# A change to a kernel

A Trainium2 kernel in raw Bass. Each change is traced through the code before it is run; then its result is given, and at the end why.

## The inputs

From the reference program:

~~~python
kernel_name = 'mk_adaln_ffn_d2_seqx_r8_36c87a'
~~~

The reference program's inputs, by name, type and shape:

~~~text
x: float32 [128, 32, 256]
itok_B_0_7: int32 [128]
L0_cond_weights: float32 [8, 32, 32]
L0_ffn_Wg: float32 [256, 4]
L0_ffn_bg: float32 [4]
L0_ffn_W1: float32 [4, 256, 1024]
L0_ffn_W2: float32 [4, 1024, 256]
L1_cond_Wg: float32 [256, 1024]
L1_cond_Wu: float32 [256, 1024]
L1_cond_Wd: float32 [1024, 256]
L1_cond_Ag: float32 [8, 256, 16]
L1_cond_Bg: float32 [8, 16, 1024]
L1_cond_Au: float32 [8, 256, 16]
L1_cond_Bu: float32 [8, 16, 1024]
L1_cond_Ad: float32 [8, 1024, 16]
L1_cond_Bd: float32 [8, 16, 256]
L1_ffn_weight: float32 [256, 256]
L1_ffn_scale_weight: float32 [256]
L1_ffn_bias: float32 [256]
~~~

## The kernel

This version passes the check below. Parts that the changes do not touch are left out, as marked.

~~~python
import concourse.bass as bass
from concourse import mybir
from contextlib import ExitStack
import numpy as np
P = 128
# ... lines 6 to 11 stand in the diff
BT = 512
GB = BT // P
NB0, NB1 = E * CAP // BT, TOK // BT
NAD = 8
C = 2
SB = BT // 32
# ... lines 18 to 20 left out
SEARCH_STEPS, SEARCH_BITS = 10, 3
HIGH_STEPS, LOW_BITS = 5, 15
CAND = 2 ** SEARCH_BITS - 1
SUMS = 4
RANK = 16
PAIR = 2
ROWB = 2 * HID
ROWP = D + E
# ... lines 29 to 31 left out
F2_COLS = {"cols": 9, "iota": P, "before": P, "restart": 2 * E * G, "behind": E * G, "gate_b": E,
           "scale": D, "out_bias": KD, "steps": HIGH_STEPS * CAND}
I_COLS = {"subj": G, "sample": TOK // 32}
def shape_constants():
# ... lines 36 to 38 left out
    return {
# ... lines 40 to 47 left out
        "steps": np.broadcast_to(np.concatenate([np.arange(1, CAND + 1) * 2.0 ** (SEARCH_BITS * (HIGH_STEPS - 1 - i))
                                                 for i in range(HIGH_STEPS)]).astype(np.float32), (P, CAND * HIGH_STEPS)),
        "behind": np.broadcast_to(np.repeat(np.arange(E - 1, -1, -1, dtype=np.float32), G), (P, E * G)),
    }
def adaln_moe_lora(nc, A, outT):
    f32, f32r, bf16 = mybir.dt.float32, mybir.dt.float32r, mybir.dt.bfloat16
    i32, u32, i16 = mybir.dt.int32, mybir.dt.uint32, mybir.dt.int16
    ALU, ACT, AX = mybir.AluOpType, mybir.ActivationFunctionType, mybir.AxisListType
# ... lines 56 to 60 left out
    with ctx:
        offset_of = {}
        cursor = [(nc.sbuf_base + 63) // 64 * 64]
        def sb(name, shape, dt):
            t = nc.alloc_sbuf_tensor_at(name, shape, dt, offset=cursor[0])
            offset_of[name] = cursor[0]
            cursor[0] += (int(np.prod(shape[1:])) * (2 if dt == bf16 else 4) + 31) // 32 * 32
            assert cursor[0] <= nc.sbuf_usable_end, (name, cursor[0])
            return t
        def two(name, shape):
            return sb(name + "_hi", shape, f32r), sb(name + "_lo", shape, f32r)
        def sem(name):
            return ctx.enter_context(nc.semaphore(name))
# ... lines 74 to 82 left out
        ident, iota, before, restart = vf["ident"], vf2["iota"], vf2["before"], vf2["restart"]
        cols, out_bias, gate_b, wf_scale = vf2["cols"], vf2["out_bias"], vf2["gate_b"], vf2["scale"]
# ... lines 85 to 87 left out
        steps = vf2["steps"].rearrange("p (i j) -> p i j", j=CAND)
# ... lines 89 to 129 left out
        w1, w2 = two("w1", [P, KD, HID]), two("w2", [P, KH, D])
        w1_raw, w2_raw = sb("w1_raw", [P, KD, HID], f32), sb("w2_raw", [P, KH, D], f32)
# ... lines 132 to 146 left out
        y_sb = [sb(f"y_sb{i}", [P, GB, D], f32) for i in range(2)]
        top_at = cursor[0]
        raw_wd, raw_bd = sb("raw_wd", [P, KH, D], f32), sb("raw_bd", [P, 1, D], f32)
# ... lines 150 to 152 left out
        bd_pair = [sb(f"bd_pair{i}", [P, 2, D], f32r) for i in range(2)]
# ... lines 154 to 156 left out
        wdT = sb("wdT", [P, KD, HID], f32)
# ... lines 158 to 170 left out
        goes_is, sample_id = sb("goes_is", [P, P], bf16), sb("sample_id", [P, P], bf16)
        pair_prod = sb("pair_prod", [P, NB1 * 2, NAD], f32)
        assert cursor[0] <= late_at
        cursor[0] = hid_at
        bdT = sb("bdT", [P, KD, P], f32)
# ... lines 176 to 194 stand in the diff
        before_b, ones_b = sb("before_b", [P, P], bf16), sb("ones_b", [P, P], bf16)
        score = sb("score", [P, E, G], f32)
        t_eg = [sb(f"t_eg{i}", [P, E, G], f32) for i in range(2)]
        above = sb("above", [P, E, 2, G], bf16)
# ... lines 199 to 201 left out
        thr_high, thr_bits = sb("thr_high", [P, E], i32), sb("thr_bits", [P, E], i32)
# ... lines 203 to 206 left out
        x1_first, x1T_first = sb("x1_first", [P, GB, D], f32), sb("x1T_first", [P, KD, BT], f32)
        first_id, slot_f = sb("first_id", [P, SB, 32], f32), sb("slot_f", [P, GB], f32)
        assert cursor[0] <= offset_of["xs1_hi"]
        cursor[0] = offset_of["w1_raw"]
        pick = sb("pick", [P, GB, BT], f32r)
        y_last = two("y_last", [P, GB, D])
        assert cursor[0] <= offset_of["pos_r"]
        cursor[0] = work_at
        x1_sb = [sb(f"x1_sb{i}", [P, GB, D], f32) for i in range(2)]
# ... lines 216 to 223 left out
        prod = [[sb(f"prod{j}_{i}", [P, BT], f32) for i in range(2)] for j in range(2)]
# ... lines 225 to 228 left out
        bank = [ctx.enter_context(nc.psum_tensor(f"bank{i}", [P, BT], f32)) for i in range(8)]
        def y_at(b, q):
            if b == NB0 - 1:
                return bank[4 + q][:, 0:D]
            return bank[2 + 2 * (b % 2) + q // 2][:, (q % 2) * D:(q % 2 + 1) * D]
# ... lines 234 to 238 left out
        fold_w_in, raw0_in, raw1_in, wg_in = sem("fold_w_in"), sem("raw0_in"), sem("raw1_in"), sem("wg_in")
        flat_out = sem("flat_out")
        x1_init, spare_out = sem("x1_init"), sem("spare_out")
        zeroed = sem("zeroed")
# ... lines 243 to 255 stand in the diff
        gathered, scattered = [sem(f"gathered{i}") for i in range(GB)], sem("scattered")
        up0, gelu0, hid0, down0 = sem("up0"), sem("gelu0"), sem("hid0"), sem("down0")
        xsT, xs_hi, xs_lo = sem("xsT"), sem("xs_hi"), sem("xs_lo")
        y_out = sem("y_out")
# ... lines 260 to 276 left out
        def pieces(t):
            n = max(1, 1024 // t.shape[2])
            return [slice(a, min(a + n, t.shape[1])) for a in range(0, t.shape[1], n)]
# ... lines 280 to 283 left out
        SPLITS1 = [*(p for r, w in ((wg_raw, wg), (wu_raw, wu)) for k in range(KD) for p in halves(r, *w, k)),
                   *rows_of(a_raw[:, 0:KD, :], *ag, KD), *rows_of(a_raw[:, KD:2 * KD, :], *au, KD),
                   *halves(b_raw[:, :, 0:HID], *bg, 0), *halves(b_raw[:, :, HID:2 * HID], *bu, 0),
                   *rows_of(raw_wd, *wd, 2), *rows_of(raw_bd, *bd, 1)]
# ... lines 288 to 301 stand in the diff
            n = BT // 2 if b in (0, NB0 - 1) else BT
            return b, s % KH, part, slice(part * n, (part + 1) * n), slice(0, n)
# ... lines 304 to 311 stand in the diff
        def last_stores(queue, side):
            t, n = NB1 - 1, SB // 4
            mine = [[(2 * j + side) * n + i for i in range(n)] for j in range(2)]
            to = [[queue.value_load(sample_at[0:1, t * SB + i:t * SB + i + 1], min_val=0, max_val=TOK // 32 - 1) for i in half]
                  for half in mine]
            for j in range(2):
                queue.wait_ge(out_ev, KD * (NB1 + j))
                for i, s_ in zip(mine[j], to[j]):
                    queue.dma_start(out_v[:, :, bass.ds(s_, 1), :], out_sb[1][:, :, i * 32:(i + 1) * 32].unsqueeze(2)
# ... lines 321 to 323 left out
        def _(sp):
# ... lines 325 to 332 left out
            for i in range(8):
                sp.dma_start(x_sb[:, i * GB:(i + 1) * GB, 0:D], x_v[:, i * GB:(i + 1) * GB, :]).then_inc(x_in[i], 16)
            sp.wait_ge(x_in[5], 16)
            def load_w1(e):
                sp.dma_start(w1_raw[:, :, :], A["L0_ffn_W1"][e].rearrange("(k p) n -> p k n", p=P)).then_inc(raw0_in, 16)
# ... lines 338 to 341 left out
            for dst, src in ((wfT, A["wfT"]), (wdT, A["wdT"]), (bdT, A["bdT"])):
                sp.dma_start(dst[:, :, :], src.rearrange("(k p) n -> p k n", p=P)).then_inc(fold_w_in, 16)
            sp.wait_ge(zeroed, 2)
            for rows, n in ((x1_rows, D), (flat_rows, ROWP)):
# ... lines 346 to 365 left out
            for e in range(1, E):
                if e == 1:
                    sp.wait_ge(lo0, LO_ALL)
# ... lines 369 to 379 left out
            for i, part in enumerate(b_all):
                sp.dma_start(b_rows[i * P:(i + 1) * P, :], part[:, 0, 0:ROWB].bitcast(f32)).then_inc(b_out, 16)
                sp.dma_start(bd_rows[i * P:(i + 1) * P, :], part[:, 0, ROWB:].bitcast(f32)).then_inc(b_out, 16)
            for t in range(NB1 - 1):
                sp.wait_ge(out_ev, KD * (t + 1))
                for i in range(SB):
                    s_ = sp.value_load(sample_at[0:1, t * SB + i:t * SB + i + 1], min_val=0, max_val=TOK // 32 - 1)
                    sp.dma_start(out_v[:, :, bass.ds(s_, 1), :], out_sb[t % 2][:, :, i * 32:(i + 1) * 32].unsqueeze(2)
# ... lines 388 to 392 left out
        def _(pool):
# ... lines 394 to 398 left out
            pool.tensor_copy(mix[96:128, :, 96:128], mix_row[96:128, :, :]).then_inc(mixed, 1)
# ... lines 400 to 410 left out
            def scatter(b):
                e, half = b // 2, b % 2
                if b:
                    pool.wait_ge(scattered, 16 * GB * b)
                for q in range(GB):
                    pool.wait_ge(y_out, GB * b + q + 1)
                    pool.indirect_dma_start(
# ... lines 418 to 423 stand in the diff
            for b in range(NB0):
                if b + 1 < NB0:
                    gather(b + 1)
                if b == 1:
# ... lines 428 to 474 left out
        def _(act):
# ... lines 476 to 482 left out
            for q in range(4):
                act.wait_ge(z_mm, q + 1)
                act.activation(zT[:, q, :], bank[q][:, 0:2 * P], ACT.Copy).then_inc(z_ev, 1)
            act.wait_ge(mix_rows, 1)
            act.wait_ge(zeroed, 3)
            for j in range(3):
                r = slice(32 * j, 32 * j + 32)
                act.activation(mix[r, :, r], mix_row[r, :, :], ACT.Copy).then_inc(mixed, 1)
# ... lines 491 to 493 left out
            for n in range(ITEMS - 1):
# ... lines 495 to 508 left out
                if n in (ROWS_FIRST + 3, ROWS_FIRST + 5):
# ... lines 510 to 512 left out
                    act.activation(w1[0][:, k, :], w1_raw[:, k, :], ACT.Copy).then_inc(hi0, 1)
                if n == G - 1:
                    act.wait_ge(raw0_in, 32)
                    for a in pieces(w2_raw):
                        act.activation(w2[0][:, a, :], w2_raw[:, a, :], ACT.Copy).then_inc(hi0, 1)
# ... lines 518 to 527 left out
            def slot_scales(b):
                act.activation(slot_p[:, b // 2, b % 2 * GB:(b % 2 + 1) * GB], xg[:, :, D + b // 2], ACT.Copy).then_inc(slot_in, 1)
# ... lines 530 to 547 left out
            def adapter_column(t, par, i):
                at_ = act.value_load(pair_at[0:1, bass.ds(2 * t + i, 1)], min_val=0, max_val=P - RANK)
# ... lines 550 to 557 left out
            act.activation(raw_bd[:, 0, :], bank[(ITEMS - 1) % 4][:, 0:D], ACT.Copy).then_inc(item_ev, 1)
            first_hi(1)
            for s in range(STEPS0):
                b, h, part, _, n = step0(s)
# ... lines 562 to 593 left out
                if b % 2 and b < NB0 - 1:
# ... lines 595 to 597 left out
                    act.activation(w1[0][:, :, hc], w1_raw[:, :, hc], ACT.Copy).then_inc(nw_hi, 1)
# ... lines 599 to 604 left out
            def adapter_columns(t, par, done):
                act.wait_ge(*done)
# ... lines 607 to 657 left out
        def _(dve):
            n_chain = 0
            def link(ins):
                nonlocal n_chain
                n_chain += 1
                ins.then_inc(chain, 1)
                dve.wait_ge(chain, n_chain)
            def over(ap, n):
                return ap.unsqueeze(len(ap.shape)).to_broadcast(list(ap.shape) + [n])
# ... lines 667 to 672 left out
            def z_masked(q):
                dve.wait_ge(z_tr, q + 1)
                src = bank[4 + q % 2][:, 0:2 * P].rearrange("p (g r) -> p g r", r=32)[:, :, 0:E]
                dve.tensor_tensor(z_own[:, :, q * G:(q + 1) * G].rearrange("p a (g e) -> p a g e", e=E),
                                  src.unsqueeze(1).to_broadcast([P, NAD, 8, E]),
                                  over(subj_mask[:, :, q * 8:(q + 1) * 8], E), ALU.mult).then_inc(z_in, 1)
# ... lines 679 to 687 left out
            dve.memset(ones_b[:, :], 1.0).then_inc(mix_rows, 1)
# ... lines 689 to 696 left out
            dve.wait_ge(logit_mm, 4)
            link(dve.tensor_tensor(logit[:, :, :].rearrange("p e g -> p g e"), bank[6][:, 0:P].rearrange("p (g e) -> p g e", e=E),
                                   gate_b.unsqueeze(1).to_broadcast([P, G, E]), ALU.add))
            def done(ins):
                nonlocal n_chain
                n_chain += 1
                ins.then_inc(chain, 1)
                return n_chain
# ... lines 705 to 710 left out
            dve.wait_ge(chain, i)
# ... lines 712 to 718 left out
            dve.wait_ge(chain, ge)
            ranked_ = rank_add(1)
            dve.wait_ge(chain, i)
            i = done(dve.tensor_tensor(m2[:, :], neg[:, :], rest_[:, :], ALU.max))
            dve.wait_ge(chain, ranked_)
            ranked_ = rank_subtract(1)
            dve.wait_ge(chain, i)
            i = done(dve.tensor_tensor(neg[:, :], m2[:, :], m1[:, :], ALU.subtract))
            dve.wait_ge(chain, ranked_)
            ranked_ = rank_add(2)
            dve.wait_ge(chain, i)
            i = done(dve.tensor_scalar(neg[:, :], neg[:, :], -87.0, None, ALU.max))
            dve.wait_ge(chain, ranked_)
            ranked_ = rank_subtract(2)
            dve.wait_ge(chain, i)
            i = done(dve.tensor_scalar(n_f[:, :], neg[:, :], LOG2E, MAGIC + 127.0, ALU.mult, ALU.add))
            dve.wait_ge(chain, ranked_)
            ranked_ = rank_add(3)
            dve.wait_ge(chain, i)
            i = done(dve.tensor_scalar(p1[:, :], n_f[:, :], -(MAGIC + 127.0), None, ALU.add))
            dve.tensor_scalar(n_i[:, :].bitcast(u32), n_f[:, :].bitcast(u32), 23, None, ALU.logical_shift_left)
            dve.wait_ge(chain, ranked_)
            ranked_ = rank_subtract(3)
            dve.wait_ge(chain, i)
            i = done(dve.scalar_tensor_tensor(r_[:, :], p1[:, :], -LN2_HI, neg[:, :], ALU.mult, ALU.add))
            dve.wait_ge(chain, ranked_)
            dve.tensor_scalar(unused[:, :, :], rank[:, :, :], 2.0, None, ALU.is_ge)
            dve.wait_ge(chain, i)
# ... lines 747 to 753 left out
            dve.scalar_tensor_tensor(t_eg[0][:, :, :], rank[:, :, :], 0.0,
                                     p1[:, :].unsqueeze(1).to_broadcast([P, E, G]), ALU.is_equal, ALU.mult)
            link(dve.tensor_tensor(p2[:, :], t_[:, :], p1[:, :], ALU.mult))
            link(dve.scalar_tensor_tensor(t_eg[1][:, :, :], rank[:, :, :], 1.0,
                                          p2[:, :].unsqueeze(1).to_broadcast([P, E, G]), ALU.is_equal, ALU.mult))
            dve.tensor_tensor(prob[:, :, :], t_eg[0][:, :, :], t_eg[1][:, :, :], ALU.add).then_inc(prob_in, 1)
            dve.wait_ge(prob_in, 1)
# ... lines 761 to 809 stand in the diff
                flat = lambda t: t[:, es, :, :].rearrange("p e a g -> p (e a g)")
                link(dve.tensor_tensor_scan(flat(incl), restart[:, 0:n * 2 * G], counts[:, 1, cs], 0.0, ALU.mult, ALU.add))
# ... lines 812 to 829 stand in the diff
                n = G // parts
                i = done(dve.tensor_tensor(onehot_q[:, g, :, :], pos_q[:, e, g, :].unsqueeze(2).to_broadcast([P, n, Q2, C]),
                                           iota_q[:, :, :].unsqueeze(1).to_broadcast([P, n, Q2, C]), ALU.is_equal))
                dve.tensor_tensor(onehot_r[:, g, :].rearrange("p g (r c) -> p g r c", c=C),
                                  pos_r[:, e, g, :].unsqueeze(2).to_broadcast([P, n, R2 // C, C]),
                                  iota_b[:, 0:R2].rearrange("p (r c) -> p r c", c=C).unsqueeze(1).to_broadcast([P, n, R2 // C, C]),
                                  ALU.is_equal)
                dve.wait_ge(chain, i)
                dve.tensor_tensor(slotted[:, g, :, :], onehot_q[:, g, :, :],
                                  vals[:, g, :].unsqueeze(2).to_broadcast([P, n, Q2, C]), ALU.mult).then_inc(route_in, 1)
            def route_read(e):
# ... lines 841 to 843 left out
                link(dve.scalar_tensor_tensor(route_t[:, 0, :], routed[:, :, 1], float(P), routed[:, :, 0], ALU.mult, ALU.add))
                dve.scalar_tensor_tensor(slot_row[:, e, :], route_t[:, 0, :], -1.0 * P, route_t[:, 1, :], ALU.add, ALU.add
                                         ).then_inc(route_out, 1)
            for part in range(4):
                route_make(0, part)
            route_read(0)
            def first_lo(c):
                dve.wait_ge(xs_hi, c + 1)
                hi, lo = (t[:, :, c * P:(c + 1) * P] for t in xs[0])
                dve.tensor_tensor(lo, bank[FIRST_BANKS[c]][:, 0:KD * P].rearrange("p (k n) -> p k n", k=KD), hi.bitcast(f32),
                                  ALU.subtract).then_inc(xs_lo, 1)
            def first_w2_lo(i):
                a = pieces(w2_raw)[i]
                dve.wait_ge(hi0, KD + i + 1)
                dve.tensor_tensor(w2[1][:, a, :], w2_raw[:, a, :], w2[0][:, a, :].bitcast(f32), ALU.subtract).then_inc(lo0, 1)
            def slots_lo(b, k, src):
                dve.wait_ge(xs_hi, parts_before(b) + k + 1)
                hi, lo = xs[b % 2]
                dve.tensor_tensor(lo[:, k, :], src[:, :], hi[:, k, :].bitcast(f32), ALU.subtract).then_inc(xs_lo, 1)
            n_new = 0
            def new_lo(lo, hi, r, done):
# ... lines 865 to 867 left out
                dve.tensor_tensor(lo, r, hi.bitcast(f32), ALU.subtract).then_inc(done, 1)
# ... lines 869 to 906 left out
            def sample_goes():
# ... lines 908 to 910 left out
                link(dve.tensor_reduce(goes_to[:, :], off_at[:, :], AX.X, ALU.add))
                link(dve.tensor_scalar(goes_to[:, :], goes_to[:, :], sample_rank[:, :], 1.0 / NAD, ALU.add, ALU.mult))
                link(dve.tensor_copy(sample_id[:, :], cols[:, 0:1].to_broadcast([P, P])))
                dve.tensor_scalar(goes_is[:, :], iota, goes_to[:, :], None, ALU.is_equal).then_inc(placed, 1)
            def pair_rows():
                link(dve.tensor_tensor(pair_prod[:, :, :], pair_is[:, :, :, :].rearrange("p t i a -> p (t i) a"),
                                       adapter_id.unsqueeze(1).to_broadcast([P, NB1 * 2, NAD]), ALU.mult))
                link(dve.tensor_reduce(pair_id[:, :, :].rearrange("p t i -> p (t i)"), pair_prod[:, :, :], AX.X, ALU.add))
                link(dve.tensor_scalar(pair_at[:, :], pair_id[:, :, :].rearrange("p t i -> p (t i)"), float(RANK), None, ALU.mult))
                link(dve.tensor_tensor(b_row_f[:, 0, :], pair_id[:, :, 1], pair_id[:, :, 0], ALU.subtract))
                link(dve.scalar_tensor_tensor(b_row_f[:, 1, :], b_row_f[:, 0, :], cols[:, 3:4], pair_id[:, :, 0], ALU.mult, ALU.add))
                dve.tensor_scalar(b_row[:, :], b_row_f[:, 1, :], float(RANK), cols[:, 5:6], ALU.mult, ALU.add)
                dve.tensor_scalar(bd_row[:, 0, 0:NB1 - 1], b_row_f[:, 1, 0:NB1 - 1], float(RANK), cols[:, 8:9], ALU.mult, ALU.add)
                for i in range(2):
                    last = dve.tensor_scalar(bd_row[:, i, NB1 - 1:], b_row_f[:, 1, NB1 - 1:], float(RANK), cols[:, 6 + i:7 + i],
# ... lines 926 to 928 left out
                link(dve.scalar_tensor_tensor(mask_t, iota[:, 0:SB].unsqueeze(1).to_broadcast([P, NB1, SB]), float(NAD),
                                              over(fill8[:, :], SB), ALU.mult, ALU.is_lt))
                dve.tensor_scalar(adapter_mask[:, :], adapter_mask[:, :], cols[:, 4:5], cols[:, 3:4], ALU.mult, ALU.add
                                  ).then_inc(packed_in, 1)
            def sample_rows():
                dve.wait_ge(ids_mm, 1)
                dve.tensor_copy(sample_at[:, :], bank[2][:, 0:P]).then_inc(ids_in, 1)
                for b4 in range(4):
                    r = slice(32 * b4, 32 * b4 + 32)
                    dve.tensor_scalar(x1_row[r, :], bank[2][r, 0:P].rearrange("p (j b) -> p j b", b=4)[:, :, b4], 32.0,
                                      cols[r, 2:3], ALU.mult, ALU.add).then_inc(ids_in, 1)
            def first_tokens():
                dve.wait_ge(ids_in, 5)
                dve.tensor_copy(slot_f[:, :], slot_row[:, E - 1, GB:2 * GB])
                link(dve.scalar_tensor_tensor(first_id[:, :, :], over(sample_at[:, 0:SB], 32), 32.0,
                                              iota[:, 0:32].unsqueeze(1).to_broadcast([P, SB, 32]), ALU.mult, ALU.add))
            def picked(q):
                dve.tensor_scalar(pick[:, q, :], first_id[:, :, :].rearrange("p s n -> p (s n)"), slot_f[:, q:q + 1], None,
                                  ALU.is_equal).then_inc(pick_in, 1)
            def last_lo(q):
# ... lines 949 to 955 stand in the diff
            first_w2_lo(1)
            for s in range(STEPS0):
                b, h, part, _, n = step0(s)
                hi, lo = hid[s % 4]
                dve.wait_ge(gelu0, s + 1)
                dve.tensor_tensor(lo[:, n], hf[s % 2][:, n], hi[:, n].bitcast(f32), ALU.subtract).then_inc(hid0, 1)
                if s in (1, 2):
# ... lines 963 to 968 stand in the diff
                    if h == 1:
                        dve.wait_ge(route_mm, b + 1)
                    route_make(b + 1, h - 1)
                if b < E - 1 and h == 7 and (b or part):
                    route_read(b + 1)
                if s in SPLIT_STEPS:
                    i = SPLIT_STEPS.index(s)
                    dve.wait_ge(hi1, i + 1)
                    dve.tensor_tensor(SPLITS1[i][2], SPLITS1[i][0], SPLITS1[i][1].bitcast(f32), ALU.subtract).then_inc(lo1, 1)
                if b % 2 and b < NB0 - 1:
                    hc = slice(h * P, (h + 1) * P)
                    new_lo(w1[1][:, :, hc], w1[0][:, :, hc], w1_raw[:, :, hc], w1_new)
# ... lines 981 to 986 left out
                if s in PLAN_STEPS:
                    i = PLAN_STEPS.index(s)
# ... lines 989 to 1005 left out
            def masked(dst, src, t, r=slice(None), at_=0, n=SB):
# ... lines 1007 to 1009 left out
            def x1_low(par, n, k, src):
                dve.wait_ge(x1_act, n)
                dve.tensor_tensor(x1s[par][1][:, k, :], src, x1s[par][0][:, k, :].bitcast(f32),
                                  ALU.subtract).then_inc(x1_lo, 1)
# ... lines 1014 to 1016 left out
            def first_u():
# ... lines 1018 to 1021 left out
                dve.tensor_tensor(ug[0][64:96, :], um[0:32, :], ug[0][0:32, :].bitcast(f32), ALU.subtract).then_inc(u_lo, 1)
                dve.tensor_copy(uu[0][0:32, :], um[32:64, :])
                dve.wait_ge(uu_hi, 1)
                dve.tensor_tensor(uu[0][64:96, :], um[32:64, :], uu[0][32:64, :].bitcast(f32), ALU.subtract).then_inc(uu_first, 1)
            def u_low(t, par):
                for j, u in enumerate((ug[par], uu[par])):
                    dve.wait_ge(u_hi, 2 * t + j)
                    dve.tensor_tensor(u[64:96, :], um[32 * j:32 * j + 32, :], u[32 * j:32 * j + 32, :].bitcast(f32),
                                      ALU.subtract).then_inc(u_lo, 1)
            def finish_v(t):
                dve.wait_ge(v_mm, t + 1)
                dve.tensor_copy(v_sum[32:64, :], bank[6][0:32, :]).then_inc(v_add, 1)
                for i in range(1, 4):
                    r, to = slice(32 * i, 32 * i + 32), slice(32 * i + 32, 32 * i + 64) if i < 3 else slice(0, 32)
                    dve.wait_ge(v_add, 4 * t + i)
                    dve.tensor_tensor(v_sum[to, :], bank[6][r, :], v_sum[r, :], ALU.add).then_inc(v_add, 1)
                dve.wait_ge(v_add, 4 * t + 4)
                masked(vm, v_sum, t, slice(0, 32)).then_inc(v_ev, 1)
# ... lines 1040 to 1043 left out
                dve.tensor_tensor(vm_hi[32:64, :], vm[0:32, :], vm_hi[0:32, :].bitcast(f32), ALU.subtract).then_inc(v_lo, 1)
            def finish_last_v():
                dve.wait_ge(v_mm, NB1)
                for j in range(2):
                    c = slice(j * BT // 2, (j + 1) * BT // 2)
                    masked(vm, bank[6], NB1 - 1, at_=j * SB // 2, n=SB // 2).then_inc(v_ev, 1)
# ... lines 1050 to 1052 left out
                    dve.tensor_tensor(vs[:, c], vm[:, c], vm_hi[:, c].bitcast(f32), ALU.subtract).then_inc(v_lo, 1)
# ... lines 1054 to 1068 left out
            def steps1(t, par, pair, first, last):
                for h in range(KH):
# ... lines 1071 to 1087 left out
                    dve.tensor_tensor(hid1[h % 4][1][:, :], prod[par][h][:, :], hid1[h % 4][0][:, :].bitcast(f32),
                                      ALU.subtract).then_inc(hid1_s, 1)
# ... lines 1090 to 1118 left out
        def _(pe):
# ... lines 1120 to 1136 left out
            def logits(q):
# ... lines 1138 to 1143 left out
                last.then_inc(logit_mm, 1)
            def z_by_token(q):
# ... lines 1146 to 1148 left out
                for c in range(2):
                    last = pe.transpose(bank[4 + q % 2][:, c * P:(c + 1) * P], zT[:, q, c * P:(c + 1) * P], ident)
# ... lines 1151 to 1158 left out
            pe.wait_ge(mixed, 4)
            def item(n):
# ... lines 1161 to 1167 left out
                if n < G:
                    if n % GB == 0:
                        pe.wait_ge(x_in[n // GB], 16)
                    last = pe.matmul(out[:, 0:D], mix[:, n, :], x_sb[:, n, 0:D], start=True, stop=True)
                else:
                    for k in range(KD):
                        last = pe.matmul(out[:, 0:D], bdT[:, k, :], wfT_s[:, k, :], start=k == 0, stop=k == KD - 1)
                last.then_inc(item_mm, 1)
            def fold_half(n, a):
                if n == G:
                    pe.wait_ge(fold_in, 1)
# ... lines 1179 to 1181 left out
                for k in range(KD):
                    last = pe.matmul(bank[n % 4][:, a * D:(a + 1) * D], wdT[:, k, h * P:(h + 1) * P], wfT_s[:, k, :],
                                     start=k == 0, stop=k == KD - 1)
                if a:
                    last.then_inc(item_mm, 1)
# ... lines 1187 to 1205 stand in the diff
            pe.matmul(bank[5][:, 2 * E * G:4 * E * G], ones_b[:, :], marks, start=True, stop=True).then_inc(ranked, 1)
            for n in range(G, G + FOLDS_FIRST):
                item(n)
            def keep_busy(n, into, parts):
                for _ in range(n):
                    pe.matmul(into[:, :], parts[0][:, 0, 0:P], parts[0][:, 0, 0:BT], start=True, stop=True)
# ... lines 1212 to 1222 left out
            def slots_transposed(b, k, into):
                pe.wait_ge(xs_lo, parts_before(b) + k)
                for c in range(GB):
                    pe.wait_ge(gathered[c], 16 * (b + 1))
                    last = pe.transpose(into[:, c * P:(c + 1) * P].bitcast(f32r), xg[:, c, k * P:(k + 1) * P].bitcast(f32r), ident_r[:, :])
# ... lines 1228 to 1232 left out
            pe.wait_ge(hi0, KD)
# ... lines 1234 to 1244 left out
            pe.wait_ge(lo0, LO_W1)
# ... lines 1246 to 1254 left out
            def down(s, split=False):
                b, h, part, _, n = step0(s)
                if s == 0:
                    pe.wait_ge(lo0, LO_ALL)
# ... lines 1259 to 1271 left out
            for s in range(STEPS0):
                b, h, part, c, n = step0(s)
# ... lines 1274 to 1279 left out
                if s in (0, KH):
                    pe.wait_ge(xs_hi, 2 * part + 2)
                if s == KH:
                    pe.wait_ge(xs_lo, 2 * part + 2)
# ... lines 1284 to 1317 left out
            def low_rank_down(t, par, steps):
                pe.wait_ge(prod1, KH * t + steps[-1] + 1)
                for h in steps:
                    r = slice(32 * (h % 4), 32 * (h % 4) + 32)
                    last = pe.matmul(bank[6][r, :], ad_pair[par][:, h, :], prod[par][h][:, :], start=h < 4, stop=h >= 4,
                                     skip_group_check=True, tile_position=(0, 32 * (h % 4)))
                if steps[-1] == KH - 1:
                    last.then_inc(v_mm, 1)
            def low_rank(par):
                for k in range(KD):
                    a = a_pair[par][:, k, :, :].rearrange("p a r -> p (a r)")
                    pe.matmul(bank[7][:, :], a, x1s[par][0][:, k, :], start=k == 0, stop=False, skip_group_check=True)
                    last = pe.matmul(bank[7][0:64, :], a[:, 0:64], x1s[par][1][:, k, :], start=False, stop=k == KD - 1,
                                     skip_group_check=True)
# ... lines 1332 to 1345 left out
            def pair_half(par, pair, i, u, out, h, done, t):
# ... lines 1347 to 1357 left out
                pe.matmul(out[:, :], b_pair[par][:, i * HID + h * P:i * HID + (h + 1) * P], u[:, :], start=False, stop=True,
                          skip_group_check=True).then_inc(done, 1)
# ... lines 1360 to 1391 left out
            def finish(t, par, pair):
# ... lines 1393 to 1396 left out
                for k in range(KD):
                    last = pe.matmul(bank[4 + k][:, :], bd_pair[par][:, 0, k * P:(k + 1) * P], vm_hi[:, :], start=False, stop=True,
                                     skip_group_check=True)
# ... lines 1400 to 1447 left out
            def first_lo(h):
                hc = slice(h * P, (h + 1) * P)
                for i, (w_hi, _) in enumerate((wg, wu)):
                    for k in range(KD):
                        pe.matmul(bank[2 * i + h][:, :], w_hi[:, k, hc], x1s[0][1][:, k, :], start=False, stop=False,
                                  skip_group_check=True)
# ... lines 1454 to 1526 left out
~~~

## The check

Each version is built for the chip and then run in the instruction-level simulator with its race detector on. The run must end, and the outputs must be finite and agree with the reference within bounds. A version can fail by a data race, a semaphore race, a deadlock, NaN or inf, wrong values, a read of memory that it has not written, or a refusal by the build. The simulator fills memory that was never written with NaN and refuses most reads of bytes that still belong to an earlier tile.

## Change 1, to the kernel above

~~~diff
--- before.py
+++ after.py
@@ -6,6 +6,7 @@
 TOK, D, HID = 4096, 256, 1024
 G = TOK // P
 E, CAP = 4, 1024
+EH = E // 2
 Q = CAP // P
 R2, Q2 = P // 2, 2 * CAP // P
 KD, KH = D // P, HID // P
@@ -176,19 +177,20 @@
         wfT = sb("wfT", [P, KD, D], f32)
         wfT_s = sb("wfT_s", [P, KD, D], f32)
         subj_mask = sb("subj_mask", [P, NAD, G], f32)
-        zT, logitT = sb("zT", [P, 4, 2 * P], f32), sb("logitT", [P, P], f32)
+        zT = sb("zT", [P, 4, 2 * P], f32)
         logit = sb("logit", [P, E, G], f32)
         top2, low2 = sb("top2", [P, 2, G], f32), sb("low2", [P, 2, G], f32)
         is_ge = [sb(f"is_ge{i}", [P, E - 1 - i, G], f32) for i in range(E - 1)]
         rank, unused = sb("rank", [P, E, G], f32), sb("unused", [P, E, G], f32)
         t_g = [sb(f"t_g{i}", [P, G], f32) for i in range(10)]
         prob = sb("prob", [P, E, G], f32)
-        key, cand = sb("key", [P, G, E], i16), sb("cand", [P, CAND, E], i16)
-        passed = sb("passed", [P, CAND, G, E], bf16)
-        passed_n = sb("passed_n", [P, E, CAND], f32)
+        key = [sb(f"key{i}", [P, G, EH], i16) for i in range(2)]
+        cand = [sb(f"cand{i}", [P, CAND, EH], i16) for i in range(2)]
+        passed = [sb(f"passed{i}", [P, CAND, G, EH], bf16) for i in range(2)]
+        passed_n = [sb(f"passed_n{i}", [P, EH, CAND], f32) for i in range(2)]
         kept = [[sb(f"kept{i}{j}", [P, E, CAND + 1], f32) for j in range(2)] for i in range(2)]
         high_key, low_key = sb("high_key", [P, E, G], i32), sb("low_key", [P, E, G], i32)
-        key_f = sb("key_f", [P, 2, G, E], f32)
+        key_f = [sb(f"key_f{i}", [P, 2, G, EH], f32) for i in range(2)]
         assert cursor[0] <= y_sb_at, (cursor[0], y_sb_at)
         cursor[0] = y_sb_at
         zeros, subj_f = sb("zeros", [P, ROWP], f32), sb("subj_f", [P, G], f32)
@@ -243,13 +245,13 @@
         z_mm, z_ev, z_tr, z_in, blocks_in = sem("z_mm"), sem("z_ev"), sem("z_tr"), sem("z_in"), sem("blocks_in")
         mix_rows, mixed = sem("mix_rows"), sem("mixed")
         prob_in, rows_in, slot_in = sem("prob_in"), sem("rows_in"), sem("slot_in")
-        logit_mm, logit_ev, logit_tr = sem("logit_mm"), sem("logit_ev"), sem("logit_tr")
+        logit_mm = sem("logit_mm")
         fold_in, item_mm, item_ev = sem("fold_in"), sem("item_mm"), sem("item_ev")
         ident_in = sem("ident_in")
         hi0, lo0 = sem("hi0"), sem("lo0")
         hi1, lo1 = sem("hi1"), sem("lo1")
         chain = sem("chain")
-        asked, counted = sem("asked"), sem("counted")
+        asked, counted = sem("asked"), [sem("counted_low"), sem("counted_high")]
         ranks_in, ranked = sem("ranks_in"), sem("ranked")
         vals_in = sem("vals_in")
         route_in, route_mm, route_out = sem("route_in"), sem("route_mm"), sem("route_out")
@@ -288,14 +290,12 @@
         SPLIT_STEPS = [*range(13, 17), *range(21, 25), 29, 30, 31, *range(32, 38), 42, 43]
         assert len(SPLITS1) == len(SPLIT_STEPS)
         ITEMS = G + KH // 2 + 1
-        ROWS_FIRST, WF_STEP = 12, 8
-        ASKED = slice(0, 20), slice(20, G)
-        IDLE_STEPS = [2] * SEARCH_STEPS
+        ROWS_FIRST = 12
         ROW_STEPS = [2] * SEARCH_STEPS
         assert ROWS_FIRST + sum(ROW_STEPS) == G and len(ROW_STEPS) == SEARCH_STEPS
         LAST0 = KH * NB0
         STEPS0 = LAST0 + 2 * KH
-        MAKE_STEPS = (4, 6, 8, 10)
+        MAKE_STEPS = (6, 8, 10, 12)
         def step0(s):
             b = min(max(s // KH - 1, 0), NB0 - 1)
             part = int(KH <= s < 2 * KH or s >= LAST0 + KH)
@@ -304,8 +304,7 @@
         PLAN_STEPS = [*range(5 * KH + 2, 6 * KH + 2), *range(7 * KH, 8 * KH)]
         WAIT_ROWS, FOLDS_FIRST = 2, 2
         FIRST_BANKS = (6, 7, 4, 5)
-        LO_STEPS = (4, 5, 6, 7)
-        LO_W1, LO_ALL = len(LO_STEPS), len(LO_STEPS) + 2
+        LO_W1, LO_ALL = 2 * KD, 2 * KD + 2
         def parts_before(b):
             return GB + KD * (b - 1) if b else 0
         out_v = outT.rearrange("k p (s n) -> p k s n", n=32)
@@ -418,6 +417,9 @@
                         out=x1_rows[:, :],
                         out_offset=bass.IndirectOffsetOnAxis(ap=slot_row[:, e, half * GB + q:half * GB + q + 1], axis=0),
                         in_=y_sb[half][:, q, :], in_offset=None, compute_op=ALU.add).then_inc(scattered, 16)
+            pool.wait_ge(fold_w_in, 48)
+            pool.tensor_tensor(wfT_s[:, :, :], wfT[:, :, :], wf_scale.unsqueeze(1).to_broadcast([P, KD, D]),
+                               ALU.mult).then_inc(fold_in, 1)
             pool.wait_ge(flat_out, 128)
             pool.wait_ge(spare_out, 32)
             gather(0)
@@ -761,49 +763,77 @@
             by_e = lambda t: t.rearrange("p e g -> p g e")
             link(dve.tensor_scalar(high_key[:, :, :].bitcast(u32), prob[:, :, :].bitcast(u32), LOW_BITS, None, ALU.logical_shift_right))
             dve.tensor_scalar(low_key[:, :, :].bitcast(u32), prob[:, :, :].bitcast(u32), 2 ** LOW_BITS - 1, None, ALU.bitwise_and)
-            link(dve.scalar_tensor_tensor(key[:, :, :], by_e(unused[:, :, :]), -100.0, by_e(high_key[:, :, :]), ALU.mult, ALU.add))
-            counts = bank[7][:, 0:E * CAND * SUMS].rearrange("p (j g e) -> p e j g", e=E, j=CAND)
+            halves_e = [slice(0, EH), slice(EH, E)]
+            for hf_, es in enumerate(halves_e):
+                keyed = done(dve.scalar_tensor_tensor(key[hf_][:, :, :], by_e(unused[:, es, :]), -100.0, by_e(high_key[:, es, :]),
+                                                      ALU.mult, ALU.add))
+            def step_kept(i):
+                return kept[i >= HIGH_STEPS][i % 2]
+            def found(hf_):
+                return kept[0][HIGH_STEPS % 2][:, halves_e[hf_], CAND]
+            def sums(i, hf_):
+                dve.wait_ge(counted[hf_], i + 1)
+                counts = bank[(7, 5)[hf_]][:, 0:EH * CAND * SUMS].rearrange("p (j g e) -> p e j g", e=EH, j=CAND)
+                return done(dve.tensor_reduce(passed_n[hf_][:, :, :], counts, AX.X, ALU.add))
+            def met(i, hf_, summed):
+                dve.wait_ge(chain, summed)
+                return done(dve.scalar_tensor_tensor(step_kept(i)[:, halves_e[hf_], 0:CAND], passed_n[hf_][:, :, :], float(CAP),
+                                                     cand[hf_][:, :, :].rearrange("p j e -> p e j"), ALU.is_ge, ALU.mult))
+            def best(i, hf_, met_):
+                dve.wait_ge(chain, met_)
+                es = halves_e[hf_]
+                to = thr_bits[:, es] if i == SEARCH_STEPS - 1 else kept[i >= HIGH_STEPS][(i + 1) % 2][:, es, CAND]
+                return done(dve.tensor_reduce(to, step_kept(i)[:, es, :], AX.X, ALU.max))
+            def next_cand(i, hf_, best_):
+                dve.wait_ge(chain, best_)
+                return done(dve.tensor_tensor(cand[hf_][:, :, :],
+                                              step_kept(i)[:, halves_e[hf_], CAND].unsqueeze(1).to_broadcast([P, CAND, EH]),
+                                              over(steps[:, i % HIGH_STEPS, :], EH), ALU.add))
+            def ask(hf_, ready):
+                dve.wait_ge(chain, ready)
+                dve.tensor_tensor(passed[hf_][:, :, :, :], key[hf_][:, :, :].unsqueeze(1).to_broadcast([P, CAND, G, EH]),
+                                  cand[hf_][:, :, :].unsqueeze(2).to_broadcast([P, CAND, G, EH]), ALU.is_ge).then_inc(asked, 1)
+            def low_keys(best_):
+                for hf_ in range(2):
+                    dve.wait_ge(chain, best_[hf_])
+                    last = done(dve.tensor_tensor(key_f[hf_][:, 0, :, :], key[hf_][:, :, :],
+                                                  found(hf_).unsqueeze(1).to_broadcast([P, G, EH]), ALU.subtract))
+                for hf_ in range(2):
+                    dve.wait_ge(chain, last - 1 + hf_)
+                    done(dve.scalar_tensor_tensor(key_f[hf_][:, 1, :, :], key_f[hf_][:, 0, :, :], 2.0 ** LOW_BITS,
+                                                  by_e(low_key[:, halves_e[hf_], :]), ALU.mult, ALU.add))
+                for hf_ in range(2):
+                    dve.wait_ge(chain, last + 1 + hf_)
+                    done(dve.tensor_scalar(key[hf_][:, :, :], key_f[hf_][:, 1, :, :], 0.0, 2.0 ** LOW_BITS - 1, ALU.max, ALU.min))
+            first = next_cand(0, 0, keyed - 1)
+            second = next_cand(0, 1, keyed)
             for i in range(SEARCH_STEPS):
-                high = i < HIGH_STEPS
-                now, then = kept[not high][i % 2], kept[not high][(i + 1) % 2]
-                step = steps[:, i % HIGH_STEPS, :]
-                if i == HIGH_STEPS:
-                    found = kept[0][HIGH_STEPS % 2][:, :, CAND]
-                    link(dve.tensor_tensor(key_f[:, 0, :, :], key[:, :, :], found.unsqueeze(1).to_broadcast([P, G, E]), ALU.subtract))
-                    link(dve.scalar_tensor_tensor(key_f[:, 1, :, :], key_f[:, 0, :, :], 2.0 ** LOW_BITS, by_e(low_key[:, :, :]),
-                                                  ALU.mult, ALU.add))
-                    done(dve.tensor_scalar(key[:, :, :], key_f[:, 1, :, :], 0.0, 2.0 ** LOW_BITS - 1, ALU.max, ALU.min))
-                link(dve.tensor_tensor(cand[:, :, :], now[:, :, CAND].unsqueeze(1).to_broadcast([P, CAND, E]), over(step, E), ALU.add))
-                for g in ASKED:
-                    n = g.stop - g.start
-                    dve.tensor_tensor(passed[:, :, g, :], key[:, g, :].unsqueeze(1).to_broadcast([P, CAND, n, E]),
-                                      cand[:, :, :].unsqueeze(2).to_broadcast([P, CAND, n, E]), ALU.is_ge).then_inc(asked, 1)
+                ask(0, first)
+                ask(1, second)
                 if i == 0:
                     done(dve.tensor_tensor(score[:, :, :], prob[:, :, :], unused[:, :, :], ALU.subtract))
                 if i == HIGH_STEPS:
-                    done(dve.tensor_scalar(thr_high[:, :], found, 2.0 ** LOW_BITS, None, ALU.mult))
-                if i == WF_STEP:
-                    dve.wait_ge(fold_w_in, 48)
-                    dve.tensor_tensor(wfT_s[:, :, :], wfT[:, :, :], wf_scale.unsqueeze(1).to_broadcast([P, KD, D]),
-                                      ALU.mult).then_inc(fold_in, 1)
-                if i in LO_STEPS:
-                    k, at_ = LO_STEPS.index(i) // 2, LO_STEPS.index(i) % 2 * HID // 2
-                    dve.wait_ge(hi0, k + 1)
-                    dve.tensor_tensor(w1[1][:, k, at_:at_ + HID // 2], w1_raw[:, k, at_:at_ + HID // 2],
-                                      w1[0][:, k, at_:at_ + HID // 2].bitcast(f32), ALU.subtract).then_inc(lo0, 1)
-                dve.wait_ge(counted, i + 1)
-                link(dve.tensor_reduce(passed_n[:, :, :], counts, AX.X, ALU.add))
-                link(dve.scalar_tensor_tensor(now[:, :, 0:CAND], passed_n[:, :, :], float(CAP), cand[:, :, :].rearrange("p j e -> p e j"),
-                                              ALU.is_ge, ALU.mult))
-                if i < SEARCH_STEPS - 1:
-                    link(dve.tensor_reduce(then[:, :, CAND], now[:, :, :], AX.X, ALU.max))
-            link(dve.tensor_reduce(thr_bits[:, :], now[:, :, :], AX.X, ALU.max))
+                    done(dve.tensor_scalar(thr_high[:, :], kept[0][HIGH_STEPS % 2][:, :, CAND], 2.0 ** LOW_BITS, None, ALU.mult))
+                first = met(i, 0, sums(i, 0))
+                second = sums(i, 1)
+                first = best(i, 0, first)
+                second = met(i, 1, second)
+                if i + 1 in (HIGH_STEPS, SEARCH_STEPS):
+                    second = best(i, 1, second)
+                    if i + 1 == HIGH_STEPS:
+                        low_keys((first, second))
+                        first = next_cand(i + 1, 0, first)
+                        second = next_cand(i + 1, 1, second)
+                else:
+                    first = next_cand(i + 1, 0, first)
+                    second = next_cand(i + 1, 1, best(i, 1, second))
+            dve.wait_ge(chain, second)
             link(dve.tensor_tensor(thr[:, :].bitcast(i32), thr_high[:, :], thr_bits[:, :], ALU.bitwise_or))
             thr_b = over(thr[:, :], G)
             dve.tensor_tensor(above[:, :, 0, :], score[:, :, :], thr_b, ALU.is_gt)
             dve.tensor_tensor(above[:, :, 1, :], score[:, :, :], thr_b, ALU.is_equal).then_inc(ranks_in, 1)
             dve.wait_ge(ranked, 1)
-            def places(es):
+            def prefixes(es):
                 cs = slice(es.start * 2 * G, es.stop * 2 * G)
                 n = es.stop - es.start
                 counts = bank[5][:, :].rearrange("p (i c) -> p i c", i=2)
@@ -812,18 +842,22 @@
                 link(dve.tensor_tensor(flat(prefix), flat(incl), counts[:, 1, cs], ALU.subtract))
                 dve.tensor_scalar(need[:, es], incl[:, es, 0, G - 1], -1.0, float(CAP), ALU.mult, ALU.add)
                 link(dve.tensor_tensor(flat(prefix), flat(prefix), counts[:, 0, cs], ALU.add))
+            def chosen(es):
                 need_b = over(need[:, es], G)
                 dve.tensor_tensor(t_eg[1][:, es, :], prefix[:, es, 1, :], need_b, ALU.min)
                 link(dve.tensor_tensor(t_eg[0][:, es, :], prefix[:, es, 1, :], need_b, ALU.is_lt))
                 dve.tensor_tensor(pos_i[0][:, es, :], t_eg[1][:, es, :], prefix[:, es, 0, :], ALU.add)
                 link(dve.tensor_tensor(t_eg[0][:, es, :], t_eg[0][:, es, :], above[:, es, 1, :], ALU.mult))
+            def quarters(es):
                 dve.tensor_scalar(pos_i[1][:, es, :], pos_i[0][:, es, :], 6, None, ALU.logical_shift_right)
                 link(dve.tensor_tensor(t_eg[0][:, es, :], t_eg[0][:, es, :], above[:, es, 0, :], ALU.add))
                 dve.tensor_scalar(pos_i[0][:, es, :], pos_i[0][:, es, :], R2 - 1, None, ALU.bitwise_and)
                 link(dve.tensor_scalar(t_eg[0][:, es, :], t_eg[0][:, es, :], -64.0, 64.0, ALU.mult, ALU.add))
+            def positions(es):
                 dve.tensor_copy(pos_r[:, es, :, :], over(pos_i[0][:, es, :], C))
                 link(dve.tensor_tensor(pos_q[:, es, :, :], over(pos_i[1][:, es, :], C), over(t_eg[0][:, es, :], C), ALU.add))
-            places(slice(0, 1))
+            for part_of in (prefixes, chosen, quarters, positions):
+                part_of(slice(0, 1))
             dve.wait_ge(vals_in, 1)
             def route_make(e, part, parts=4):
                 g = slice(part * G // parts, (part + 1) * G // parts)
@@ -949,7 +983,13 @@
                 dve.wait_ge(y_hi, q + 1)
                 dve.scalar_tensor_tensor(y_last[1][:, q, :], y_at(NB0 - 1, q), slot_p[:, E - 1, GB + q:GB + q + 1],
                                          y_last[0][:, q, :].bitcast(f32), ALU.mult, ALU.subtract).then_inc(y_lo, 1)
-            places(slice(1, E))
+            later = slice(1, E)
+            prefixes(later)
+            for k in range(KD):
+                dve.wait_ge(hi0, k + 1)
+                for at_ in range(0, HID, HID // 2):
+                    dve.tensor_tensor(w1[1][:, k, at_:at_ + HID // 2], w1_raw[:, k, at_:at_ + HID // 2],
+                                      w1[0][:, k, at_:at_ + HID // 2].bitcast(f32), ALU.subtract).then_inc(lo0, 1)
             first_w2_lo(0)
             for c in range(2):
                 first_lo(c)
@@ -963,6 +1003,12 @@
                     first_lo(s + 1)
                 if h in (4, 6) and b + 1 < NB0 and (b or part):
                     slots_lo(b + 1, (4, 6).index(h), bank[6])
+                if s == 3:
+                    chosen(later)
+                if s == 4:
+                    quarters(later)
+                if s == 5:
+                    positions(later)
                 if s in MAKE_STEPS:
                     route_make(1, MAKE_STEPS.index(s))
                 if 0 < b < E - 1 and 1 <= h < 5:
@@ -1187,19 +1233,15 @@
             for n in range(ROWS_FIRST):
                 item(n)
             for i in range(SEARCH_STEPS):
-                for part, asked_g in enumerate(ASKED):
-                    pe.wait_ge(asked, 2 * i + part + 1)
-                    for at_ in range(asked_g.start, asked_g.stop, SUMS):
-                        g = slice(at_, at_ + SUMS)
-                        last = pe.matmul(bank[7][:, 0:E * CAND * SUMS], ones_b[:, :],
-                                         passed[:, :, g, :].rearrange("p j g e -> p j (g e)"),
-                                         start=at_ == 0, stop=at_ == G - SUMS,
-                                         skip_group_check=True)
-                last.then_inc(counted, 1)
+                for hf_, into in enumerate((bank[7], bank[5])):
+                    pe.wait_ge(asked, 2 * i + hf_ + 1)
+                    for at_ in range(0, G, SUMS):
+                        last = pe.matmul(into[:, 0:EH * CAND * SUMS], ones_b[:, :],
+                                         passed[hf_][:, :, at_:at_ + SUMS, :].rearrange("p j g e -> p j (g e)"),
+                                         start=at_ == 0, stop=at_ == G - SUMS, skip_group_check=True)
+                    last.then_inc(counted[hf_], 1)
                 for n in range(ROWS_FIRST + sum(ROW_STEPS[:i]), ROWS_FIRST + sum(ROW_STEPS[:i + 1])):
                     item(n)
-                for _ in range(IDLE_STEPS[i]):
-                    pe.matmul(bank[4][:, 0:P], ones_b[:, :], before_b[:, :], start=True, stop=True)
             pe.wait_ge(ranks_in, 1)
             marks = above[:, :, :, :].rearrange("p e a g -> p (e a g)")
             pe.matmul(bank[5][:, 0:2 * E * G], before_b[:, :], marks, start=True, stop=True)
~~~

### Trace

1. The hunks, in order.
- `EH = E // 2` = 2.
- `logitT` dropped; `key`, `cand`, `passed`, `passed_n`, `key_f` split into two halves of EH experts; `kept` stays whole.
- Semaphores `logit_ev`, `logit_tr` dropped; `counted` becomes two.
- `WF_STEP`, `ASKED`, `IDLE_STEPS` dropped; `MAKE_STEPS` = (6, 8, 10, 12).
- `LO_W1, LO_ALL` = 2·KD, 2·KD+2.
- Pool gains the `wfT_s` multiply (`fold_w_in`, `fold_in`).
- DVE search rewritten as two interleaved halves on `chain`, reading bank 7 and bank 5.
- `places` split into `prefixes`, `chosen`, `quarters`, `positions`.
- The `w1[1]` low parts move after `route_read(0)`, behind `prefixes(later)`.
- `chosen`, `quarters`, `positions` for experts 1..3 at s = 3, 4, 5.
- PE counts into bank 7 and bank 5; idle matmuls into bank 4 removed.

2. Constants and space. KD = 256/128 = 2, so LO_W1 = 4 and LO_ALL = 6, as before; the moved loop increments `lo0` 2×2 = 4 times ahead of `first_w2_lo(0)`, so the order of counts is kept. The halves add up to the old sizes plus padding, and `logitT` frees 512 bytes.

3. Chain numbering at the start. Let c be the value after the `high_key` link. The `key` writes are c+1 and c+2, so `keyed` = c+2. `next_cand(0, 0, keyed - 1)` waits c+1 and returns c+3; `next_cand(0, 1, keyed)` returns c+4. `ask(0, first)` waits c+3, which covers `key[0]` and `cand[0]`; `ask(1, second)` waits c+4, which covers `key[1]` and `cand[1]`. Both reads are ordered.

4. An ordinary trip, i = 1, with n the count after the asks. `sums(1,0)` = n+1, `met` waits n+1 and is n+2, `sums(1,1)` = n+3, `best(…,0)` waits n+2 and is n+4, `met(…,1)` waits n+3 and is n+5. `next_cand(2,0)` waits n+4 and is n+6; `best(…,1)` waits n+5 and is n+7; `next_cand(2,1)` waits n+7 and is n+8. `step_kept(i+1)` equals the `to` of `best` for i+1 ≠ 5, so the column read is the one written. Can the next `ask` overwrite `passed[hf_]` under PE? `dve.wait_ge(counted[hf_], i + 1)` came earlier and closes it. Can PE restart bank 7 before `sums` has read it? `asked` 2(i+1)+1 follows a chain wait at n+6 > n+1, so no; bank 5 likewise through n+8 > n+3. The two halves use different banks, so a DVE read of one beside a PE write of the other does not collide.

5. The trip i = 4, where i+1 = HIGH_STEPS. `sums(4,0)` = n+1, `met` n+2, `sums(4,1)` n+3, `first = best` = n+4, `met(…,1)` n+5, `second = best` = n+6. In `low_keys((n+4, n+6))`:
- loop 1 waits n+4, n+6; writes `key_f[hf_][:, 0]` as n+7, n+8; `last` = n+8.
- loop 2 waits `last - 1 + hf_` = n+7, n+8; writes n+9, n+10.
- loop 3 waits `last + 1 + hf_` = n+9, n+10; writes `key[0]` as n+11 and `key[1]` as n+12.
Then `next_cand(5, 0, first)` waits n+4 (already met) and is n+13; `next_cand(5, 1, second)` is n+14. Does `ask(0, first)` see the new `key[0]`? It waits n+13, and all `chain` increments come from DVE instructions whose queue the Trainium skill's PSUM page gives as strict FIFO; n+13 counts increments only reached with n+11 and n+12 done. The rewrite of `key` is ordered before the asks. `cand[hf_]` is rewritten after `met` at n+2, n+5, both below the waited n+10. `step_kept(5)` = `kept[1][1]`, column CAND, is the same seed the old code read at i = 5; its memset lies in lines left out. `thr_high` at i = 5 reads `kept[0][1][:, :, CAND]` written at n+4 and n+6, long waited.

6. Last trip, i = 9. `best` writes `thr_bits[:, 0:2]` (n+4) and `thr_bits[:, 2:4]` (n+6); `dve.wait_ge(chain, second)` waits n+6 before the `bitwise_or`. `score` (i = 0) and `thr_high` are covered by later chain waits. Totals: `asked` reaches 20, matching PE's waits, and each `counted` 10, matching DVE's.

7. Bank 5 before the search. Earlier, `z_by_token` transposes into `bank[4 + q % 2]`, and `z_masked` reads it on DVE without a chain increment. PE's first new write waits `asked` 2, incremented by a later DVE instruction that itself waited on a chain value from instructions behind `z_masked`, provided the `z_masked` calls precede the search; those calls lie in lines left out, though their definition and the logit code stand before it. After the search, the `ranked` matmul waits `ranks_in`, which follows `sums(9,1)`. The counts occupy 2·7·4 = 56 columns; the moving operand is 7×8 = 56, and `(j g e)` matches. Items use `bank[n % 4]`, clear of 5 and 7.

8. Pool's multiply. All operands are SBUF fp32, which GpSimd may use. `fold_w_in` 48 covers three DMAs. Who orders `wf_scale` (a view of `vf2`) for Pool? The constant load lies in lines left out, as would any wait of Pool's on it; Pool already copies `mix_row`, derived after DVE work, at line 399. `wfT_s` lies from `hid_at` on; an earlier writer of those bytes is not printed, and the wait for the `wfT` DMAs in the same region precedes the write. PE reads after `pe.wait_ge(fold_in, 1)` at n = G; `item(ITEMS-1)` comes later on PE. The wait depends only on SP's DMAs, so no cycle arises.

9. Moved low parts. DVE now waits `hi0` k+1 after `route_read(0)`. ACT's `w1[0]` copies happen at n = 15, 17 of the item loop, before anything needing these counts. `pe.wait_ge(lo0, LO_W1)` depends on DVE steps that need only `route_mm` and `hi0`, issued earlier on PE and ACT as printed. SP reloads `w1_raw` after `lo0` LO_ALL, still behind all four reads.

10. Deferred positions. `prefixes(later)` reads bank 5 at the same place as before; PE's reuse (FIRST_BANKS, `y_at`) is unchanged relative to it. `chosen`, `quarters`, `positions` read only SBUF: `prefix`, `need`, `above`, `t_eg`, `pos_i`. `above` and `t_eg` are allocated from `y_sb_at`. Is `y_sb` written before s = 5? Block 0 spans s = 0..15, and its first part's down products cannot finish before `hid0` 8, after s = 7 on DVE, so y evacuation follows `quarters` and `positions`. What else overlays them is in lines left out. `route_make(1, 0)` at s = 6 reads `pos_q` after the link in `positions`; the four parts end at s = 12, and `route_read(1)` stays at s = 15. PE's wait on `route_in` for expert 1 is in lines left out; were it placed before step 12, the later MAKE_STEPS would cycle, which the printed lines do not show.

11. Weighing. No printed line gives an unordered access or an unmet wait. The riskiest new access is the `ask` read of `key` at i = 5, closed by `dve.wait_ge(chain, ready)` at n+13; next come Pool's read of `wf_scale` and the shifted routing steps, both resting on lines left out. The forecast is a pass.

Verdict before the run: it passes the check (chance of passing: 66 in 100).

### Result

The version failed with a data race.

~~~text
RaceCondition: Serialization hazard (Pool instruction with Q7 core 0 reading SBUF partitions 96-111 then Pool instruction with Q7 core 6 reading SBUF partitions 96-111): the earlier instruction is Pool instruction #8 and engine Pool is only synchronized with Pool instructions through #7 when the current instruction issues; two Q7 cores both reading, or both writing, the same 16 SBUF partitions at the same time can corrupt data and hang the Pool engine (seen on trn2 hardware). Make the Pool engine wait for the earlier instruction's completion before it issues the current one.
Earlier instruction:
I-2037 :  PL TensorCopy wait:S[mix_rows]>=1 out=[dt.float32@mix_91_set+393312:[[4096, 32], [128, 32], [1, 32]]] in=[dt.float32@mix_row_87_set+98304:[[1024, 32], [1, 1024]]]  update:S[mixed]++1
Current instruction:
I-2039 :  PL TensorTensor wait:S[fold_w_in]>=48 out=[dt.float32@wfT_s_158_set:[[512, 128], [1, 512]]] in=[dt.float32@wfT_157_set:[[512, 128], [1, 512]], dt.float32@pack_f2_50_set+653:[[946, 128], [0, 2], [1, 256]]] op=AluOpType.mult  update:S[fold_in]++1
~~~

## Trying a fix

Both instructions named are on Pool. The earlier one, #8, copies `mix_row[96:128, :, :]` into `mix`: its operand starts at partition 96, so its core 0 serves 96-111. The current one is the new `wfT_s` multiply: it starts at partition 0, so core 6 serves 96-111. Its only printed new wait, `pool.wait_ge(fold_w_in, 48)`, counts SP's three DMAs and says nothing of #8; queue order does not hold the cores apart. Moving the multiply from DVE to Pool set this off. One repair is to make Pool wait for the copy's completion. The copy increments `mixed` once and ACT's three copies give the other three, so only a count of 4 proves it; a count of 1 could come from ACT. Waiting before the multiply keeps the move.

~~~diff
--- before.py
+++ after.py
@@ -418,4 +418,5 @@
                         out_offset=bass.IndirectOffsetOnAxis(ap=slot_row[:, e, half * GB + q:half * GB + q + 1], axis=0),
                         in_=y_sb[half][:, q, :], in_offset=None, compute_op=ALU.add).then_inc(scattered, 16)
+            pool.wait_ge(mixed, 4)
             pool.wait_ge(fold_w_in, 48)
             pool.tensor_tensor(wfT_s[:, :, :], wfT[:, :, :], wf_scale.unsqueeze(1).to_broadcast([P, KD, D]),
~~~

With `mixed` at 4, Pool's own copy has completed, so cores 0 and 6 cannot overlap on partitions 96-111. The four printed increments supply the count, and ACT's three depend on `mix_rows` and `zeroed`, not on the multiply, so no printed cycle arises. The remaining risks are a fault that this one hid: the read of `wf_scale`, or left-out PE waits that do not follow the later `MAKE_STEPS`. A pass is likelier than not. Chance of passing: 80 in 100.

The patched version passed the check.

The run confirms that `pool.wait_ge(mixed, 4)` closes the reported hazard, and no other fault shows in the check; the patched version was not run on a chip. The patch cures the fault and keeps the multiply on Pool. It gives up the multiply's overlap with Pool's own copy, which had to go, and with ACT's three copies, because they share `mixed`.

## Why change 1 failed

The deciding rule comes from the message: two Q7 cores must not both read, or both write, the same 16 partitions at once, even in different tensors. The Trainium skill's "GPSIMD Engine Reference" adds that consecutive Pool instructions are no barrier between cores. In the passing kernel the multiply ran on DVE, so this pair did not exist. The message reports corruption and hangs seen on trn2.

The trace in hindsight. Step 8 went wrong. It named the neighbour, "Pool already copies `mix_row`", but only as comfort about who orders `wf_scale`. It checked operand legality, writers and cycles, and never asked whether two Pool instructions with no common bytes need an order between them.

The printed code showed the signs: the copy starts at partition 96, the multiply covers all 128, and the copy signals completion on a semaphore that the added lines do not wait on. Asking whether Pool ever waits for its own copy would have left the step open, since Q7 cores run ahead into the next instruction.

Step 11's "No printed line gives an unordered access" is therefore false, and it ranked the wrong access as riskiest. Step 9's "need only `route_mm` and `hi0`" is also too narrow, though it did not cause this failure: the moved low parts now stand behind `dve.wait_ge(ranked, 1)` and `dve.wait_ge(vals_in, 1)` as well, and the PE instructions that raise `route_mm` lie in lines left out, not "as printed". The chain counts of steps 3 to 6 hold on recount. The patched version passed, so the check shows no second fault.

To carry over. When a compute instruction is put on Pool, compare its partition ranges with those of every Pool compute instruction, before or after it, that no wait yet orders against it: reads with reads, and writes with writes. If the ranges overlap but start at different partitions, so that two cores serve the same 16 partitions (here 96:128 against all 128), check that Pool waits for the earlier one's completion before it issues the later one, even when they share no tensor.
